# Final combine phase: ring of four groups staged in the expert-weight area, in-place totals, and the last normalisation split between VectorE and ScalarE

A Trainium2 kernel in raw Bass, reviewed for correctness before it was run.

## The reference

~~~python
import numpy as np
import jax
import jax.numpy as jnp
def _softmax(x, axis=-1):
    return jax.nn.softmax(x, axis=axis)
def _gelu(x):
    return jax.nn.gelu(x, approximate=True)
def _silu(x):
    return jax.nn.silu(x)
def _sigmoid(x):
    return jax.nn.sigmoid(x)
def _layernorm(x, axis=-1, eps=1e-05):
    m = jnp.mean(x, axis=axis, keepdims=True)
    v = jnp.var(x, axis=axis, keepdims=True)
    return (x - m) / jnp.sqrt(v + eps)
def _scatter_add(tgt, idx, src, axis=0):
    return tgt.at[idx].add(src)
def _segment_sum(src, seg, n):
    return jax.ops.segment_sum(src, seg, n)
kernel_name = 'mk_seq_postln_d1_jaxref_r4_c726ed'
def setup_inputs(seed: int=0):
    np.random.seed(seed)
    _w = jnp.asarray
    def _L0_attn_setup():
        import jax, jax.numpy as jnp
        import numpy as np
        HIDDEN = 256
        HEADS = 16
        HEAD_DIM = HIDDEN // HEADS
        MAX_SEQ = 512
        def _rope_tables():
            inv_freq = 1.0 / 10000.0 ** (jnp.arange(0, HEAD_DIM, 2, dtype=jnp.float32) / HEAD_DIM)
            t = jnp.arange(MAX_SEQ, dtype=jnp.float32)
            freqs = t[:, None] * inv_freq[None, :]
            return (jnp.cos(freqs), jnp.sin(freqs))
        key = jax.random.key(seed)
        k1, k2, k3 = jax.random.split(key, 3)
        x = jax.random.normal(k1, (2, 512, HIDDEN), dtype=jnp.float32)
        qkv_w = jax.random.normal(k2, (HIDDEN, 3 * HIDDEN), dtype=jnp.float32) * 0.02
        qkv_b = jnp.zeros((3 * HIDDEN,), dtype=jnp.float32)
        out_w = jax.random.normal(k3, (HIDDEN, HIDDEN), dtype=jnp.float32) * 0.02
        out_b = jnp.zeros((HIDDEN,), dtype=jnp.float32)
        return {'x': x, 'qkv_w': qkv_w, 'qkv_b': qkv_b, 'out_w': out_w, 'out_b': out_b}
    _L0_attn_in = _L0_attn_setup()
    def _L0_ffn_setup():
        import jax, jax.numpy as jnp
        import numpy as np
        TOP_K = 2
        EPS = 1e-05
        def layer_norm(x, g, b):
            mu = jnp.mean(x, axis=-1, keepdims=True)
            var = jnp.mean(jnp.square(x - mu), axis=-1, keepdims=True)
            return (x - mu) * jax.lax.rsqrt(var + EPS) * g + b
        key = jax.random.key(seed)
        ks = jax.random.split(key, 12)
        B, S, D, F, E = (2, 512, 256, 1024, 8)
        std = 0.02
        return {'x': jax.random.normal(ks[0], (B, S, D), jnp.float32), 'g1': jnp.ones((D,), jnp.float32), 'be1': jnp.zeros((D,), jnp.float32), 'mix_w': jax.random.normal(ks[1], (D, D), jnp.float32) * std, 'mix_b': jnp.zeros((D,), jnp.float32), 'g2': jnp.ones((D,), jnp.float32), 'be2': jnp.zeros((D,), jnp.float32), 'router_w': jax.random.normal(ks[2], (D, E), jnp.float32) * std, 'w1': jax.random.normal(ks[3], (E, D, F), jnp.float32) * std, 'b1': jnp.zeros((E, F), jnp.float32), 'w2': jax.random.normal(ks[4], (E, F, D), jnp.float32) * std, 'b2': jnp.zeros((E, D), jnp.float32)}
    _L0_ffn_in = _L0_ffn_setup()
    _d = {'L0_attn_x': _L0_attn_in['x'], 'L0_attn_qkv_w': _L0_attn_in['qkv_w'], 'L0_attn_qkv_b': _L0_attn_in['qkv_b'], 'L0_attn_out_w': _L0_attn_in['out_w'], 'L0_attn_out_b': _L0_attn_in['out_b'], 'L0_ffn_g1': _L0_ffn_in['g1'], 'L0_ffn_be1': _L0_ffn_in['be1'], 'L0_ffn_mix_w': _L0_ffn_in['mix_w'], 'L0_ffn_mix_b': _L0_ffn_in['mix_b'], 'L0_ffn_g2': _L0_ffn_in['g2'], 'L0_ffn_be2': _L0_ffn_in['be2'], 'L0_ffn_router_w': _L0_ffn_in['router_w'], 'L0_ffn_w1': _L0_ffn_in['w1'], 'L0_ffn_b1': _L0_ffn_in['b1'], 'L0_ffn_w2': _L0_ffn_in['w2'], 'L0_ffn_b2': _L0_ffn_in['b2']}
    _x0 = _d['L0_attn_x']
    _d['L0_attn_x'] = jax.random.normal(jax.random.fold_in(jax.random.key(seed), 1), (2, 2048, 256), dtype=_x0.dtype)
    del _x0
    return _d
def reference(L0_attn_x, L0_attn_qkv_w, L0_attn_qkv_b, L0_attn_out_w, L0_attn_out_b, L0_ffn_g1, L0_ffn_be1, L0_ffn_mix_w, L0_ffn_mix_b, L0_ffn_g2, L0_ffn_be2, L0_ffn_router_w, L0_ffn_w1, L0_ffn_b1, L0_ffn_w2, L0_ffn_b2):
    def _L0_attn_ref(x, qkv_w, qkv_b, out_w, out_b):
        import jax, jax.numpy as jnp
        import numpy as np
        HIDDEN = 256
        HEADS = 16
        HEAD_DIM = HIDDEN // HEADS
        MAX_SEQ = 512
        def _rope_tables():
            inv_freq = 1.0 / 10000.0 ** (jnp.arange(0, HEAD_DIM, 2, dtype=jnp.float32) / HEAD_DIM)
            t = jnp.arange(MAX_SEQ, dtype=jnp.float32)
            freqs = t[:, None] * inv_freq[None, :]
            return (jnp.cos(freqs), jnp.sin(freqs))
        b, s, _ = x.shape
        qkv = x @ qkv_w + qkv_b
        qkv = qkv.reshape(b, s, HEADS, 3 * HEAD_DIM).transpose(0, 2, 1, 3)
        q, k, v = jnp.split(qkv, 3, axis=-1)
        cos_tab, sin_tab = _rope_tables()
        cos = cos_tab[:HEADS][None, :, None, :]
        sin = sin_tab[:HEADS][None, :, None, :]
        def rot(u):
            u1 = u[..., :HEAD_DIM // 2]
            u2 = u[..., HEAD_DIM // 2:]
            return jnp.concatenate([u1 * cos - u2 * sin, u2 * cos + u1 * sin], axis=-1)
        q = rot(q)
        k = rot(k)
        scores = jnp.einsum('bhqd,bhkd->bhqk', q, k) / HEAD_DIM ** 0.5
        attn = jax.nn.softmax(scores.astype(jnp.float32), axis=-1).astype(scores.dtype)
        out = jnp.einsum('bhqk,bhkd->bhqd', attn, v)
        out = out.transpose(0, 2, 1, 3).reshape(b, s, HEADS * HEAD_DIM)
        return out @ out_w + out_b
    def _L0_ffn_ref(x, g1, be1, mix_w, mix_b, g2, be2, router_w, w1, b1, w2, b2):
        import jax, jax.numpy as jnp
        import numpy as np
        TOP_K = 2
        EPS = 1e-05
        def layer_norm(x, g, b):
            mu = jnp.mean(x, axis=-1, keepdims=True)
            var = jnp.mean(jnp.square(x - mu), axis=-1, keepdims=True)
            return (x - mu) * jax.lax.rsqrt(var + EPS) * g + b
        res = x
        n = layer_norm(x, g1, be1)
        x = res + n + (n @ mix_w + mix_b)
        res = x
        n = layer_norm(x, g2, be2)
        B, S, D = n.shape
        E = w1.shape[0]
        flat = n.reshape(-1, D)
        probs = jax.nn.softmax(flat @ router_w, axis=-1)
        topw, topi = jax.lax.top_k(probs, TOP_K)
        combine = jnp.sum(jax.nn.one_hot(topi, E, dtype=flat.dtype) * topw[..., None], axis=1)
        h = jax.nn.silu(jnp.einsum('td,edf->tef', flat, w1) + b1)
        y = jnp.einsum('tef,efd->ted', h, w2) + b2
        out = jnp.einsum('te,ted->td', combine, y)
        return res + out.reshape(B, S, D)
    x = L0_attn_x
    x = _layernorm(x + _L0_attn_ref(x, L0_attn_qkv_w, L0_attn_qkv_b, L0_attn_out_w, L0_attn_out_b), axis=-1)
    x = _layernorm(x + _L0_ffn_ref(x, L0_ffn_g1, L0_ffn_be1, L0_ffn_mix_w, L0_ffn_mix_b, L0_ffn_g2, L0_ffn_be2, L0_ffn_router_w, L0_ffn_w1, L0_ffn_b1, L0_ffn_w2, L0_ffn_b2), axis=-1)
    return x
_drawn_inputs = setup_inputs
def setup_inputs(seed=0):
    import zlib
    import numpy as np
    out = dict(_drawn_inputs(seed))
    spreads = {'L0_attn_qkv_b': (0.0, 0.1),
     'L0_attn_out_b': (0.0, 0.1),
     'L0_ffn_g1': (1.0, 0.2),
     'L0_ffn_be1': (0.0, 0.1),
     'L0_ffn_mix_b': (0.0, 0.1),
     'L0_ffn_g2': (1.0, 0.6),
     'L0_ffn_be2': (0.0, 0.8),
     'L0_ffn_b1': (0.0, 0.8),
     'L0_ffn_b2': (0.0, 0.8)}
    factors = {'L0_attn_qkv_w': 8.0, 'L0_ffn_router_w': 5.081, 'L0_ffn_w1': 6.157, 'L0_ffn_w2': 5.835}
    for name, (base, spread) in spreads.items():
        noise = np.random.default_rng([zlib.crc32(name.encode()), seed]).standard_normal(out[name].shape)
        drawn = base * np.exp(spread * noise) if base else spread * noise
        out[name] = jnp.asarray(drawn.astype(out[name].dtype))
    for name, factor in factors.items():
        out[name] = (out[name] * factor).astype(out[name].dtype)
    return out
~~~

## The kernel before

This version passed the check below.

Parts that the change does not touch are left out, as marked.

~~~python
import concourse.bass as bass
from concourse import mybir
from contextlib import ExitStack
F32 = mybir.dt.float32
BF16 = mybir.dt.bfloat16
I32 = mybir.dt.int32
U32 = mybir.dt.uint32
ALU = mybir.AluOpType
ACT = mybir.ActivationFunctionType
AX = mybir.AxisListType
B, S, D = 2, 2048, 256
H, HD = 16, 16
E, F = 8, 1024
P = 128
BH = B * H
T = B * S
NT = T // P
KT = S // P
QC = S // 512
KC = D // P
GT = 4
GROUPS = NT // GT
PARTS = 3
Q_ORDER = (0, 0, 0, 1, 1, 2)
K_ORDER = (0, 1, 2, 0, 1, 0)
ROWS = HD * len(Q_ORDER)
ROWS_M = ROWS + PARTS
EPS = 1e-5
GAP = 110.0
REGION = T + P
ROW = D + 2
TILES = 72
class Mem:
    def __init__(self, nc, stack):
        self.nc, self.stack = nc, stack
    def sb(self, name, shape, dtype):
        return self.stack.enter_context(self.nc.sbuf_tensor(name, shape, dtype))
    def ps(self, name, shape, dtype=F32):
        return self.stack.enter_context(self.nc.psum_tensor(name, shape, dtype))
    def sem(self, name):
        return self.stack.enter_context(self.nc.semaphore(name))
# ... lines 42 to 48 left out
def constants(nc, dram, keep):
    with ExitStack() as stack:
# ... lines 51 to 58 left out
        with nc.Block() as block:
            @block.sync
            def _(sp):
                sp.wait_ge(zeroed, 1)
                sp.dma_start(b_in[0:lines, :], dram["b1"].rearrange("e (c p) -> (e c) p", p=P)
                             ).then_inc(loaded, 16)
            @block.tensor
            def _(pe):
                pe.wait_ge(filled, 4)
                pe.wait_ge(loaded, 16)
                nc.tensor.transpose(p_b[:, :], b_in[:, :], keep["identity"][:, :]).then_inc(turned, 1)
            @block.vector
# ... lines 71 to 75 left out
            def _(pool):
                for tile in (keep["identity"], keep["identity16"]):
                    nc.gpsimd.memset(tile[:, :], 0.0).then_inc(filled, 1)
                pool.wait_ge(filled, 2)
                for tile in (keep["identity"], keep["identity16"]):
                    nc.gpsimd.affine_select(out=tile[:, :], in_=tile[:, :], compare_op=ALU.not_equal, fill=1.0,
                                            base=0, pattern=[[-1, P]], channel_multiplier=1).then_inc(filled, 1)
def project(nc, dram, keep, hi_all, squares, key_sum):
    with ExitStack() as stack:
# ... lines 85 to 117 left out
        with nc.Block() as block:
            def store_parts(sp, b, c):
                for ft in range(4):
# ... lines 121 to 123 left out
                    sp.dma_start(dram["qk"][ft // 2][0, rows, cols], hi_all[:, ft, bass.ds(b * S + c * 512, 512)]
                                 ).then_inc(stored[ft], 16)
                    sp.dma_start(dram["qk"][ft // 2][1:, rows, cols].rearrange("t r n -> r t n"), lower[:, ft, :, :]
                                 ).then_inc(stored[ft], 16)
            @block.sync
            def _(sp):
# ... lines 130 to 147 left out
                for i in range(4):
                    sp.wait_ge(stored[i], 32 * (GROUPS + 1))
            @block.vector
            def _(dve):
# ... lines 152 to 198 left out
            def _(act):
                act.sem_inc(xT_ready[0], 1)
                act.wait_ge(bias_ready, 1)
                with act.Fori(0, B) as b:
                    for c in range(QC):
# ... lines 204 to 206 left out
                        for ft in range(5):
                            if ft < 4:
# ... lines 209 to 212 left out
                                nc.scalar.activation(hi, p_qk[ft][:, :], ACT.Identity, bias=bias_qk[:, ft:ft + 1],
                                                     accum_out=total).then_inc(hi_ready, 1)
                            if ft > 0:
                                at = b * (4 * QC) + 4 * c + ft - 1
                                act.wait_ge(rest_ready, at + 1 + 4)
                                act.wait_ge(stored[ft - 1], b * (32 * QC) + 32 * c + 32)
                                nc.scalar.activation(lower[:, ft - 1, 0, :], rest[:, ft - 1, :], ACT.Identity
                                                     ).then_inc(mid_ready, 1)
# ... lines 221 to 232 left out
            def _(pe):
# ... lines 234 to 238 left out
                with pe.Fori(0, B) as b:
                    for c in range(QC):
# ... lines 241 to 255 left out
                        for i in range(2):
# ... lines 257 to 262 left out
                            last.then_inc(v_done, 1)
def load_head(engine, dram, bh, q_rows, k_rows, loaded):
    for n, (part_q, part_k) in enumerate(zip(Q_ORDER, K_ORDER)):
        rows = slice(n * HD, (n + 1) * HD)
        engine.dma_start(q_rows[rows, :], dram["qk"][0][part_q, bass.ds(bh * HD, HD), :]).then_inc(loaded, 16)
        engine.dma_start(k_rows[rows, :], dram["qk"][1][part_k, bass.ds(bh * HD, HD), :]).then_inc(loaded, 16)
def maxima(nc, dram, keep):
    with ExitStack() as stack:
# ... lines 271 to 289 left out
        with nc.Block() as block:
            @block.sync
            def _(sp):
                wide = sp.value_load(keep["wide"][0:1, 0:1], min_val=0, max_val=P)
                with sp.If(wide > 0):
                    sp.sem_inc(stored, 16)
                    sp.sem_inc(parts_turned, 1)
                    with sp.Fori(0, BH) as bh:
# ... lines 298 to 300 left out
                        sp.dma_start(dram["negmax"][bass.ds(bh, 1), :, :].rearrange("o t (a n) -> (o t a) n", n=P),
                                     turned[:, :]).then_inc(stored, 16)
                    sp.wait_ge(stored, 16 * (BH + 1))
            @block.tensor
            def _(pe):
                wide = pe.value_load(keep["wide"][0:1, 0:1], min_val=0, max_val=P)
                with pe.If(wide > 0):
                    with pe.Fori(0, BH) as bh:
                        pe.wait_ge(loaded, (bh + 1) * (16 * 12))
                        for qt in range(KT):
                            if qt >= 2:
# ... lines 312 to 322 left out
            def _(dve):
                wide = dve.value_load(keep["wide"][0:1, 0:1], min_val=0, max_val=P)
                with dve.If(wide > 0):
                    nc.vector.memset(columns[:, :], 0.0)
                    with dve.Fori(0, BH) as bh:
# ... lines 328 to 339 left out
                        dve.wait_ge(parts_turned, bh + 2)
                        dve.wait_ge(stored, bh * 16 + 16)
                        nc.vector.tensor_copy(turned[:, :], p_turn[0:PARTS * KT, :]).then_inc(row_ready, 1)
def bounds(nc, dram, keep, hi_all, squares, key_sum):
    with ExitStack() as stack:
        m = Mem(nc, stack)
        R = 32 * B
# ... lines 347 to 360 left out
        zeroed = m.sem("bd_zeroed")
        step = m.sem("bd_step")
        mean_ready = m.sem("bd_mean_ready")
        k_normed = m.sem("bd_k_normed")
# ... lines 365 to 370 left out
        counted = m.sem("bd_counted")
        stored = m.sem("bd_stored")
        with nc.Block() as block:
            @block.gpsimd
            def _(pool):
                nc.gpsimd.memset(select[:, :, :], 1.0).then_inc(filled, 1)
                for kc in range(KC):
                    pool.wait_ge(filled, 2 * kc + 1)
                    nc.gpsimd.affine_select(out=select[:, kc, :], in_=select[:, kc, :], compare_op=ALU.is_ge,
                                            fill=0.0, base=P * kc, pattern=[[-HD, 32]], channel_multiplier=1
                                            ).then_inc(filled, 1)
                    pool.wait_ge(filled, 2 * kc + 2)
                    nc.gpsimd.affine_select(out=select[:, kc, :], in_=select[:, kc, :], compare_op=ALU.is_ge,
                                            fill=0.0, base=HD - 1 - P * kc, pattern=[[HD, 32]],
                                            channel_multiplier=-1).then_inc(filled, 1)
# ... lines 386 to 388 left out
            def _(sp):
                sp.wait_ge(zeroed, 1)
                sp.dma_start(dram["negmax"][:, 1:, :].rearrange("h t n -> h (t n)"), zeros[:, :]).then_inc(stored, 16)
                sp.wait_ge(mid_ready, 1)
                for b in range(B):
                    sp.dma_start(dram["negmax"][b * H:(b + 1) * H, 0, :], negmid[32 * b:32 * b + H, :]
                                 ).then_inc(stored, 16)
                sp.wait_ge(stored, 16 * (1 + B))
            @block.tensor
            def _(pe):
# ... lines 399 to 420 left out
                act.wait_ge(q_normed, B)
                nc.scalar.activation(bound[:, :], p_q[0:R, :], ACT.Sqrt, scale=longest[:, 0:1]
                                     ).then_inc(bound_ready, 1)
            @block.vector
            def _(dve):
                v = nc.vector
                steps = Chain(dve, step)
                v.memset(zeros[:, :].bitcast(U32), 0).then_inc(zeroed, 1)
                v.memset(ones[:, :], 1.0)
                v.memset(widest[:, :], 0.0)
                steps.then(v.tensor_reduce(mean[:, :, :], key_sum[:, :, :].rearrange("p k (b c) -> p k b c", b=B),
                                           AX.X, ALU.add))
                steps.then(v.tensor_scalar(mean[:, :, :], mean[:, :, :], -0.5 / S, None, ALU.mult))
                dve.wait_ge(selected, 1)
                for kc in range(KC):
                    for b in range(B):
                        last = v.tensor_scalar(key_mean[:, kc, b, :], select[:, kc, :], mean[:, kc, b:b + 1], None,
                                               ALU.mult)
                last.then_inc(mean_ready, 1)
                dve.wait_ge(k_normed, B)
                v.tensor_reduce(longest[:, :], p_k[0:R, :], AX.X, ALU.max).then_inc(longest_ready, 1)
                dve.wait_ge(bound_ready, 1)
                dve.wait_ge(averaged, B)
                v.scalar_tensor_tensor(negmid[:, :], bound[:, :], -0.5, p_k[0:R, :], ALU.mult, ALU.add
                                       ).then_inc(mid_ready, 1)
                steps.then(v.scalar_tensor_tensor(bound[:, :], p_k[0:R, :], 2.0, bound[:, :], ALU.mult, ALU.add))
                steps.then(v.tensor_reduce(widest[0:R, :], bound[:, :], AX.X, ALU.max))
                v.tensor_scalar(narrow[:, :], widest[:, :], GAP, None, ALU.is_le).then_inc(narrow_ready, 1)
                dve.wait_ge(counted, 1)
                v.tensor_scalar(keep["wide"][:, :], p_q[:, 0:1], -1.0, float(P), ALU.mult, ALU.add
                                ).then_inc(keep["wide_ready"], 1)
def inverse_root(dve, steps, out, var, w):
    v, half, y = dve, w["half"], out
    v.tensor_scalar(half, var, -0.5, None, ALU.mult)
    steps.then(v.tensor_scalar(w["bits"], var.bitcast(I32), 1, None, ALU.logical_shift_right))
    steps.then(v.tensor_scalar(y.bitcast(I32), w["bits"], -1.0, float(0x5F3759DF), ALU.mult, ALU.add))
    for _ in range(2):
        steps.then(v.tensor_tensor(w["t"], y, y, ALU.mult))
        steps.then(v.tensor_tensor(w["t"], w["t"], half, ALU.mult))
        steps.then(v.scalar_tensor_tensor(y, w["t"], 1.5, y, ALU.add, ALU.mult))
    steps.then(v.tensor_tensor(w["t"], y, y, ALU.mult))
    steps.then(v.tensor_tensor(w["t"], w["t"], half, ALU.mult))
    steps.then(v.scalar_tensor_tensor(w["t"], w["t"], 0.5, y, ALU.add, ALU.mult))
    steps.then(v.tensor_tensor(y, y, w["t"], ALU.add))
ROOT_STEPS = 2 + 2 * 3 + 4
LN_STEPS = 1 + 3 + ROOT_STEPS + 1 + 1
def layer_norm(dve, steps, out, inp, w):
    for a in range(GT):
        last = dve.bn_stats(w["stats"][:, a, :], inp[:, a, :])
    steps.then(last)
    stats = w["stats"]
    dve.tensor_tensor(w["mean2"], stats[:, :, 1], stats[:, :, 4], ALU.add)
    dve.scalar_tensor_tensor(w["var"], stats[:, :, 2], D * EPS, stats[:, :, 5], ALU.add, ALU.add)
    steps.then(dve.tensor_tensor(w["apart"], stats[:, :, 1], stats[:, :, 4], ALU.subtract))
    steps.then(dve.scalar_tensor_tensor(w["apart"], w["apart"], 0.25, w["apart"], ALU.mult, ALU.mult))
    steps.then(dve.scalar_tensor_tensor(w["var"], w["var"], 1.0 / D, w["apart"], ALU.mult, ALU.add))
    inverse_root(dve, steps, w["rstd"], w["var"], w)
    steps.then(dve.scalar_tensor_tensor(w["shift"], w["mean2"], -0.5, w["rstd"], ALU.mult, ALU.mult))
    for a in range(GT):
        last = dve.tensor_scalar(out[:, a, :], inp[:, a, :], w["rstd"][:, a:a + 1], w["shift"][:, a:a + 1],
                                 ALU.mult, ALU.add)
    steps.then(last)
def norm_scratch(m, name):
    w = {"stats": m.sb(name + "_stats", [P, GT, 6], F32),
         "bits": m.sb(name + "_bits", [P, GT], I32)}
    for n in ("var", "apart", "mean2", "rstd", "shift", "half", "t"):
        w[n] = m.sb(f"{name}_{n}", [P, GT], F32)
    return {n: t[tuple(slice(None) for _ in t.shape)] for n, t in w.items()}
def attend_and_route(nc, dram, keep):
    G3 = 3
    QUAD = 4
    UNITS = H // QUAD
    CHUNKS = KT * QUAD
    NG = -(-CHUNKS // G3)
    RING = 4
    NB = UNITS * NG
    JOBS0, JOBS = UNITS - 1, 16
    assert NB % RING == 0
    with ExitStack() as stack:
        m = Mem(nc, stack)
        k_rows = keep["w1_place"][:, :].bitcast(BF16).rearrange("p (h n) -> p h n", h=H)
        probs_at = BH * KT * HD
        q_at = probs_at + RING * G3 * 512
        probs = keep["w2_place"][:, probs_at:q_at].rearrange("p (r n) -> p r n", r=RING)
        q_rows = [keep["w2_place"][:, q_at + u * 1024:q_at + (u + 1) * 1024].bitcast(BF16)
                  .rearrange("p (h n) -> p h n", h=QUAD) for u in range(2)]
        v_one = [m.sb(f"at_v{u}", [P, QUAD, KT, 2 * HD], F32) for u in range(2)]
        o_sb = [m.sb(f"at_o{u}", [P, 512], F32) for u in range(2)]
        rden = m.sb("at_rden", [P, GT, QUAD], F32)
        attn = m.sb("at_attn", [P, GT, D], F32)
        p_s = [m.ps(f"at_s{i}", [P, G3 * 512]) for i in range(2)]
        p_o = m.ps("at_po", [P, 512])
        small = m.ps("at_small", [P, 512])
        out_w = m.sb("rt_out_w", [P, KC, D], F32)
        mix_w = m.sb("rt_mix_w", [P, KC, D], F32)
        router_w = m.sb("rt_router_w", [P, KC, E], F32)
        rows = {n: m.sb("rt_" + n, [P, D], F32) for n in ("out_b", "g1", "be1", "mix_b", "g2", "be2")}
        x_in = m.sb("rt_x_in", [P, GT, D], F32)
        x1 = m.sb("rt_x1", [P, GT, D], F32)
        norm1 = m.sb("rt_norm1", [P, GT, D], F32)
        total = m.sb("rt_total", [P, GT, D], F32)
        x2 = m.sb("rt_x2", [P, GT, D], F32)
        sent_rows = m.sb("rt_sent_rows", [P, 2, GT, ROW], F32)
        turned = m.sb("rt_turned", [P, KC, 512], F32)
        w = norm_scratch(m, "rt_ln")
        logit = m.sb("rt_logit", [P, GT, E], F32)
        lmax = m.sb("rt_lmax", [P, GT], F32)
# ... lines 528 to 567 left out
        carry_ready = m.sem("rt_carry_ready")
        step = m.sem("rt_step")
        x_biased = m.sem("rt_x_biased")
        norm1_ready = m.sem("rt_norm1_ready")
        total_ready = m.sem("rt_total_ready")
        x2_ready = m.sem("rt_x2_ready")
        kept = m.sem("rt_kept")
        kept_stored = m.sem("rt_kept_stored")
        norm2_ready = m.sem("rt_norm2_ready")
# ... lines 577 to 588 left out
        STEPS = 3 * LN_STEPS + 19
# ... lines 590 to 595 left out
        with nc.Block() as block:
            @block.sync
            def _(sp):
                def load_k(b, q):
                    for n, part in enumerate(K_ORDER):
                        src = dram["qk"][1][part, (b * H + q * QUAD) * HD:(b * H + (q + 1) * QUAD) * HD, :]
                        sp.dma_start(k_rows[n * HD:(n + 1) * HD, q * QUAD:(q + 1) * QUAD, :],
                                     src.rearrange("(h w) n -> w h n", w=HD)).then_inc(loaded_k[q], 16)
                def load_q(b, c, q, unit):
                    u = q % 2
                    sp.wait_ge(scored, unit * NG + NG)
                    cols = bass.ds(c * 512, 512)
                    for n, part in enumerate(Q_ORDER):
                        src = dram["qk"][0][part, (b * H + q * QUAD) * HD:(b * H + (q + 1) * QUAD) * HD, cols]
                        sp.dma_start(q_rows[u][n * HD:(n + 1) * HD, :, :],
                                     src.rearrange("(h w) n -> w h n", w=HD)).then_inc(loaded_q[u], 16)
                    sp.dma_start(q_rows[u][ROWS:ROWS_M, :, :],
                                 dram["negmax"][b * H + q * QUAD:b * H + (q + 1) * QUAD, :, cols]
# ... lines 614 to 628 left out
                for dst, src in ((out_w, "out_w"), (mix_w, "mix_w"), (router_w, "router_w")):
                    sp.dma_start(dst[:, :, :], dram[src].rearrange("(s p) n -> p s n", p=P)).then_inc(loaded_w, 16)
                for name in rows:
                    sp.dma_start(rows[name][:, :], dram[name].partition_broadcast(P)).then_inc(loaded_w, 16)
# ... lines 633 to 654 left out
                for q in range(UNITS):
                    if q == UNITS - 1:
                        sp.wait_ge(v_copied, GROUPS * UNITS)
                        load_w("w2", range(w2_on_v))
                    sp.wait_ge(scored, 2 * NG + (GROUPS - 1) * NB + (q + 1) * NG)
                    load_w("w1", range(q * w1_on_quad, (q + 1) * w1_on_quad))
                sp.wait_ge(weighed, GROUPS * NB + 2 * NG)
                load_w("w2", range(w2_on_v, E))
                sp.wait_ge(ended, 1)
# ... lines 664 to 668 left out
                sp.wait_ge(padded, 32 * E)
                sp.wait_ge(sent, GROUPS + 1)
            @block.gpsimd
            def _(pool):
# ... lines 673 to 677 left out
                def route(i, q):
# ... lines 679 to 683 left out
                    if q == 1:
# ... lines 685 to 691 left out
                        nc.gpsimd.tensor_tensor(total[:, :, :], x1[:, :, :], x2[:, :, :], ALU.add
                                                ).then_inc(kept, 1)
                        pool.wait_ge(norm2_ready, i + 1)
                        nc.gpsimd.tensor_tensor(sent_rows[:, 1, :, 0:D], x2[:, :, :], spread("be2"), ALU.add
# ... lines 696 to 745 left out
            def _(act):
# ... lines 747 to 757 left out
                def keep_sum(i):
                    act.wait_ge(kept, i + 2)
                    act.dma_start(dram["kept"][bass.ds(i * 512, 512), :].rearrange("(a p) n -> p a n", p=P),
                                  total[:, :, :]).then_inc(kept_stored, 16)
                def router(i):
                    act.wait_ge(shifted, i + 1)
# ... lines 764 to 768 left out
                router(GROUPS - 1)
                act.wait_ge(kept_stored, 16 * (GROUPS + 1))
            @block.tensor
            def _(pe):
# ... lines 773 to 794 left out
                def turn_out(i, q, job):
# ... lines 796 to 800 left out
                    last.then_inc(small_done, 1)
                def turn(src, kc, job):
                    pe.wait_ge(small_read, job + 1)
                    for a in range(GT):
# ... lines 805 to 886 left out
            def _(dve):
# ... lines 888 to 907 left out
                def route(i, q, steps, job):
# ... lines 909 to 911 left out
                    def add_total(out):
                        for half in range(2):
                            job.arrived()
                            tiles = slice(2 * half, 2 * half + 2)
                            v.tensor_tensor(out[:, tiles, :], small[:, :].rearrange("p (a n) -> p a n", a=2),
                                            total[:, tiles, :], ALU.add).then_inc(small_read, 1)
                        dve.wait_ge(small_read, job.first + job.n + 1)
                    if q == 0:
                        turned_half(0)
                        turned_half(1)
                        dve.wait_ge(x_biased, i + 2)
                        dve.wait_ge(kept, i + 1)
                        add_total(x1)
                        layer_norm(v, steps, x1, x1, w)
# ... lines 926 to 929 left out
                    if q == 1:
# ... lines 931 to 937 left out
                        layer_norm(v, steps, sent_rows[:, 0, :, 0:D], x2, w)
                        dve.wait_ge(kept, i + 2)
                        steps.then(v.tensor_tensor(x2[:, :, :], sent_rows[:, 0, :, 0:D], spread("g2"), ALU.mult))
                        v.tensor_tensor(sent_rows[:, 0, :, 0:D], x2[:, :, :], spread("be2"), ALU.add
# ... lines 942 to 1045 left out
def experts(nc, dram, keep, kept):
    FC = F // P
    RING = 6
    with ExitStack() as stack:
# ... lines 1050 to 1076 left out
        with nc.Block() as block:
            @block.sync
            def _(sp):
                def load(turn, r):
                    i = turn * RING + r
                    row = sp.value_load(keep["tile_row"][0:1, bass.ds(i, 1)], min_val=0, max_val=E * REGION - P)
# ... lines 1083 to 1093 left out
            def _(pool):
                pool.sem_inc(y_free, RING)
                with pool.Fori(0, TILES // RING) as turn:
                    for r in range(RING):
                        i = turn * RING + r
                        pool.wait_ge(y_ready, i + 3)
                        pool.wait_ge(y_free, i + RING)
                        nc.gpsimd.tensor_tensor(spare[:, 0:1], y[:, r % 2, 0:1], y[:, r % 2, 1:2], ALU.add
                                                ).then_inc(y_seen, 1)
                        nc.gpsimd.indirect_dma_start(
                            out=dram["rows_out"], in_=y[:, r % 2, :], in_offset=None,
                            out_offset=bass.IndirectOffsetOnAxis(ap=x_in[:, r, D:D + 1].bitcast(U32), axis=0)
                        ).then_inc(scattered, 16)
                        pool.wait_ge(scattered, i * 16 + 16)
                        pool.wait_ge(y_seen, i + 1)
                        nc.gpsimd.tensor_tensor(spare[:, 1:2], y[:, r % 2, 0:1], y[:, r % 2, 1:2], ALU.add
                                                ).then_inc(y_free, 1)
            @block.scalar
            def _(act):
                act.sem_inc(h_ready, 4)
                with act.Fori(0, TILES // RING) as turn:
                    for r in range(RING):
                        i, u = turn * RING + r, r % 2
                        act.wait_ge(y_done, i + 1)
                        act.wait_ge(b1_ready, i + 1)
                        for fc in range(FC):
                            act.wait_ge(hidden, i * 2 + 1 + fc // (FC // 2))
                            last = nc.scalar.activation(hT[:, u, fc, :], p_h[u][:, fc, :], ACT.Silu,
                                                        bias=b1_now[:, r, fc:fc + 1])
                            if fc % (FC // 2) == FC // 2 - 1:
                                last.then_inc(h_ready, 1)
            @block.vector
            def _(dve):
                v = nc.vector
                def fetch(turn, r, i):
                    e = dve.value_load(keep["tile_expert"][0:1, bass.ds(i, 1)], min_val=0, max_val=E - 1)
                    dve.wait_ge(x_turned, i + 1)
# ... lines 1131 to 1140 left out
                fetch(None, 2, 2)
                def tile(turn, r, is_last):
                    i, u = turn * RING + r, r % 2
                    if not (is_last and r >= RING - 3):
                        dve.wait_ge(hidden, i * 2 + 4)
                        fetch(turn, (r + 3) % RING, i + 3)
                    e = dve.value_load(keep["tile_expert"][0:1, bass.ds(i, 1)], min_val=0, max_val=E - 1)
                    dve.wait_ge(y_done, i + 3)
# ... lines 1149 to 1154 left out
                dve.wait_ge(loaded_b2, 16)
                with dve.Fori(0, TILES // RING - 1) as turn:
                    for r in range(RING):
                        tile(turn, r, False)
                for r in range(RING):
                    tile(TILES // RING - 1, r, True)
            @block.tensor
            def _(pe):
                def turn_x(turn, r, i, first=False):
                    pe.wait_ge(loaded_x[r], turn * 16 + 16)
                    if not first:
                        pe.wait_ge(xT_ready, i)
                    for kc in range(KC):
                        last = nc.tensor.transpose(p_x[:, kc, :], x_in[:, r, kc * P:(kc + 1) * P], identity[:, :])
                    last.then_inc(x_turned, 1)
                def hide(u, i):
                    pe.wait_ge(xT_ready, i + 1)
                    pe.wait_ge(w1_ready, i + 1)
                    pe.wait_ge(h_ready, i * 2 + 2)
                    for fc in range(FC):
                        for kc in range(KC):
                            last = nc.tensor.matmul(p_h[u][:, fc, :], w1_now[:, u, kc, fc * P:(fc + 1) * P],
                                                    xT[:, u, kc, :], start=(kc == 0), stop=(kc == KC - 1))
                        if fc % (FC // 2) == FC // 2 - 1:
                            last.then_inc(hidden, 1)
                def reduce(u, i):
                    e = pe.value_load(keep["tile_expert"][0:1, bass.ds(i, 1)], min_val=0, max_val=E - 1)
                    pe.wait_ge(y_ready, i + 1)
                    for fc in range(FC):
                        pe.wait_ge(h_ready, i * 2 + 5 + fc // (FC // 2))
                        last = nc.tensor.matmul(p_y[u][:, 0:D], hT[:, u, fc, :],
                                                w2[:, bass.ds(e, 1), fc, :].rearrange("p o n -> p (o n)"),
                                                start=(fc == 0), stop=(fc == FC - 1))
                    last.then_inc(y_done, 1)
                def tile(turn, r, is_last):
                    i, u = turn * RING + r, r % 2
                    if not (is_last and r == RING - 1):
                        hide(1 - u, i + 1)
                    if not (is_last and r >= RING - 3):
                        turn_x(turn + (r + 3) // RING, (r + 3) % RING, i + 3)
                    reduce(u, i)
                pe.sem_inc(y_done, 2)
                turn_x(0, 0, 0, first=True)
                turn_x(0, 1, 1)
                hide(0, 0)
                turn_x(0, 2, 2)
                pe.wait_ge(keep["loaded_w2"], 16 * E)
                with pe.Fori(0, TILES // RING - 1) as turn:
                    for r in range(RING):
                        tile(turn, r, False)
                for r in range(RING):
                    tile(TILES // RING - 1, r, True)
def combine(nc, dram, keep, kept):
    with ExitStack() as stack:
        m = Mem(nc, stack)
        got = m.sb("cb_got", [P, 2, 2, GT, D], F32)
        half = m.sb("cb_half", [P, 2, GT, D], F32)
        total = m.sb("cb_total", [P, GT, D], F32)
        out = m.sb("cb_out", [P, 2, GT, D], F32)
        w = norm_scratch(m, "cb_ln")
        loaded = [m.sem(f"cb_loaded{u}") for u in range(2)]
        halved = m.sem("cb_halved")
        added = m.sem("cb_added")
        step = m.sem("cb_step")
        stored = [m.sem(f"cb_stored{u}") for u in range(2)]
        STEPS = LN_STEPS
        out_rows = dram["out"].rearrange("b s c -> (b s) c")
        with nc.Block() as block:
            @block.sync
            def _(sp):
                sp.sem_inc(added, 2)
                with sp.Fori(0, GROUPS // 2) as pair:
                    for u in range(2):
                        g = pair * 2 + u
                        sp.wait_ge(added, g + 1)
                        for n, src in enumerate((dram["rows_out"][bass.ds(g * 512, 512), :],
                                                 dram["rows_out"][bass.ds(g * 512 + T, 512), :])):
                            sp.dma_start(got[:, u, n, :, :], src.rearrange("(a p) n -> p a n", p=P)
                                         ).then_inc(loaded[u], 16)
            @block.gpsimd
            def _(pool):
                pool.wait_ge(keep["loaded_kept"], 16)
                with pool.Fori(0, GROUPS // 2) as pair:
                    for u in range(2):
                        pool.wait_ge(added, pair * 2 + u + 1)
                        pool.wait_ge(loaded[u], pair * 32 + 32)
                        nc.gpsimd.tensor_tensor(half[:, u, :, :], kept[:, bass.ds((pair * 2 + u) * GT, GT), :],
                                                got[:, u, 0, :, :], ALU.add
                                                ).then_inc(halved, 1)
            @block.vector
            def _(dve):
                v = nc.vector
                with dve.Fori(0, GROUPS // 2) as pair:
                    for u in range(2):
                        g = pair * 2 + u
                        steps = Chain(dve, step, g * STEPS)
                        dve.wait_ge(halved, g + 1)
                        v.tensor_tensor(total[:, :, :], half[:, u, :, :], got[:, u, 1, :, :], ALU.add
                                        ).then_inc(added, 1)
                        dve.wait_ge(added, g + 3)
                        dve.wait_ge(stored[u], pair * 16 + 16)
                        layer_norm(v, steps, out[:, u, :, :], total, w)
                        assert steps.n == STEPS, steps.n
            @block.scalar
            def _(act):
                for u in range(2):
                    act.sem_inc(stored[u], 16)
                with act.Fori(0, GROUPS // 2) as pair:
                    for u in range(2):
                        g = pair * 2 + u
                        act.wait_ge(step, (g + 1) * STEPS)
                        act.dma_start(out_rows[bass.ds(g * 512, 512), :].rearrange("(a p) n -> p a n", p=P),
                                      out[:, u, :, :]).then_inc(stored[u], 16)
                for u in range(2):
                    act.wait_ge(stored[u], 16 * (GROUPS // 2 + 1))
def program(nc, dram):
    with ExitStack() as stack:
        m = Mem(nc, stack)
        keep = {
            "identity": m.sb("identity", [P, P], F32),
            "identity16": m.sb("identity16", [P, P], BF16),
            "ends": m.sb("ends", [P, E], I32),
            "tile_expert": m.sb("tile_expert", [P, TILES], I32),
            "tile_row": m.sb("tile_row", [P, TILES], I32),
            "wide": m.sb("wide", [P, 1], I32),
            "wide_ready": m.sem("wide_ready"),
            "loaded_w1": m.sem("loaded_w1"),
            "loaded_w2": m.sem("loaded_w2"),
            "loaded_kept": m.sem("loaded_kept"),
            "b1": m.sb("b1_turned", [P, E, F // P], F32),
            "w1_place": m.sb("w1_place", [P, E * KC * F], F32),
            "w2_place": m.sb("w2_place", [P, E * F // P * D], F32),
        }
        keep["w1"] = keep["w1_place"][:, :].rearrange("p (e s n) -> p e s n", e=E, s=KC)
        keep["w2"] = keep["w2_place"][:, :].rearrange("p (e s n) -> p e s n", e=E, s=F // P)
        keep["v_all"] = keep["w2_place"][:, 0:BH * KT * HD].rearrange("p (h a w) -> p h a w", h=BH, a=KT)
        constants(nc, dram, keep)
        with ExitStack() as first:
            f = Mem(nc, first)
            hi_all = keep["w1_place"][:, 0:2 * T].bitcast(BF16).rearrange("p (k n) -> p k n", k=4)
            squares = keep["w1_place"][:, 2 * T:4 * T].bitcast(BF16).rearrange("p (k n) -> p k n", k=4)
            key_sum = f.sb("key_sum", [P, KC, GROUPS], F32)
            project(nc, dram, keep, hi_all, squares, key_sum)
            bounds(nc, dram, keep, hi_all, squares, key_sum)
        maxima(nc, dram, keep)
        attend_and_route(nc, dram, keep)
        with ExitStack() as last:
            kept = Mem(nc, last).sb("kept_rows", [P, NT, D], F32)
            experts(nc, dram, keep, kept)
            combine(nc, dram, keep, kept)
_NAMES = {'x': 'L0_attn_x', 'qkv_w': 'L0_attn_qkv_w', 'qkv_b': 'L0_attn_qkv_b', 'out_w': 'L0_attn_out_w',
          'out_b': 'L0_attn_out_b', 'g1': 'L0_ffn_g1', 'be1': 'L0_ffn_be1', 'mix_w': 'L0_ffn_mix_w',
          'mix_b': 'L0_ffn_mix_b', 'g2': 'L0_ffn_g2', 'be2': 'L0_ffn_be2', 'router_w': 'L0_ffn_router_w',
          'w1': 'L0_ffn_w1', 'b1': 'L0_ffn_b1', 'w2': 'L0_ffn_w2', 'b2': 'L0_ffn_b2'}
def _trig_table():
    import numpy as np
    inv_freq = (1.0 / 10000.0 ** (np.arange(0, HD, 2, dtype=np.float32) / np.float32(HD))).astype(np.float32)
    angle = np.arange(H, dtype=np.float32)[:, None] * inv_freq[None, :]
    return np.stack([np.cos(angle), np.sin(angle)]).astype(np.float32).reshape(-1)
def kernel(**inputs):
# ... lines 1315 to 1323 left out
    for name, a in arrays.items():
        dram[name[3:]] = nc.dram_tensor(name, a.shape, _mybir.dt.from_np(a.dtype), kind="ExternalInput").ap()
    dram["out"] = nc.dram_tensor("out_0", (B, S, D), F32, kind="ExternalOutput").ap()
    dram["qk"] = [nc.dram_tensor(f"{n}_parts", (PARTS, BH * HD, S), BF16, kind="Internal").ap() for n in "qk"]
    dram["negmax"] = nc.dram_tensor("negmax", (BH, PARTS, S), BF16, kind="Internal").ap()
    dram["rows_in"] = nc.dram_tensor("rows_in", (E * REGION, ROW), F32, kind="Internal").ap()
    dram["rows_out"] = nc.dram_tensor("rows_out", (2 * T + E * P, D), F32, kind="Internal").ap()
    dram["kept"] = nc.dram_tensor("kept", (T, D), F32, kind="Internal").ap()
# ... lines 1332 to 1335 left out
~~~

## The change

The last phase adds each token's two expert rows to its kept row, layer-normalises the sum and stores it. The change deepens its pipeline from two groups to four by staging loaded rows in `w1_place`, whose weights are no longer needed, and by keeping one in-place `total` slot per group. It splits `layer_norm` into `norm_scale`, which computes rstd and shift, and the apply step. In this phase ScalarE now does the apply as an Identity activation, so VectorE can begin the next group sooner.

~~~diff
--- before.py
+++ after.py
@@ -462,10 +462,11 @@
     steps.then(v.tensor_tensor(w["t"], w["t"], half, ALU.mult))
     steps.then(v.scalar_tensor_tensor(w["t"], w["t"], 0.5, y, ALU.add, ALU.mult))
     steps.then(v.tensor_tensor(y, y, w["t"], ALU.add))
 ROOT_STEPS = 2 + 2 * 3 + 4
-LN_STEPS = 1 + 3 + ROOT_STEPS + 1 + 1
-def layer_norm(dve, steps, out, inp, w):
+LN_SCALE_STEPS = 1 + 3 + ROOT_STEPS + 1
+LN_STEPS = LN_SCALE_STEPS + 1
+def norm_scale(dve, steps, inp, w):
     for a in range(GT):
         last = dve.bn_stats(w["stats"][:, a, :], inp[:, a, :])
     steps.then(last)
     stats = w["stats"]
@@ -475,8 +476,10 @@
     steps.then(dve.scalar_tensor_tensor(w["apart"], w["apart"], 0.25, w["apart"], ALU.mult, ALU.mult))
     steps.then(dve.scalar_tensor_tensor(w["var"], w["var"], 1.0 / D, w["apart"], ALU.mult, ALU.add))
     inverse_root(dve, steps, w["rstd"], w["var"], w)
     steps.then(dve.scalar_tensor_tensor(w["shift"], w["mean2"], -0.5, w["rstd"], ALU.mult, ALU.mult))
+def layer_norm(dve, steps, out, inp, w):
+    norm_scale(dve, steps, inp, w)
     for a in range(GT):
         last = dve.tensor_scalar(out[:, a, :], inp[:, a, :], w["rstd"][:, a:a + 1], w["shift"][:, a:a + 1],
                                  ALU.mult, ALU.add)
     steps.then(last)
@@ -1204,70 +1207,75 @@
                         tile(turn, r, False)
                 for r in range(RING):
                     tile(TILES // RING - 1, r, True)
 def combine(nc, dram, keep, kept):
+    RING = 4
     with ExitStack() as stack:
         m = Mem(nc, stack)
-        got = m.sb("cb_got", [P, 2, 2, GT, D], F32)
-        half = m.sb("cb_half", [P, 2, GT, D], F32)
-        total = m.sb("cb_total", [P, GT, D], F32)
-        out = m.sb("cb_out", [P, 2, GT, D], F32)
-        w = norm_scratch(m, "cb_ln")
-        loaded = [m.sem(f"cb_loaded{u}") for u in range(2)]
+        total = m.sb("cb_total", [P, RING, GT, D], F32)
+        w = [norm_scratch(m, f"cb_ln{u}") for u in range(2)]
+        loaded = [m.sem(f"cb_loaded{r}") for r in range(RING)]
         halved = m.sem("cb_halved")
         added = m.sem("cb_added")
         step = m.sem("cb_step")
-        stored = [m.sem(f"cb_stored{u}") for u in range(2)]
-        STEPS = LN_STEPS
+        normed = m.sem("cb_normed")
+        stored = [m.sem(f"cb_stored{r}") for r in range(RING)]
+        got = keep["w1_place"][:, 0:RING * 2 * GT * D].rearrange("p (r n a c) -> p r n a c", r=RING, n=2, a=GT)
         out_rows = dram["out"].rearrange("b s c -> (b s) c")
         with nc.Block() as block:
             @block.sync
             def _(sp):
-                sp.sem_inc(added, 2)
-                with sp.Fori(0, GROUPS // 2) as pair:
-                    for u in range(2):
-                        g = pair * 2 + u
+                sp.sem_inc(added, RING)
+                with sp.Fori(0, GROUPS // RING) as turn:
+                    for r in range(RING):
+                        g = turn * RING + r
                         sp.wait_ge(added, g + 1)
-                        for n, src in enumerate((dram["rows_out"][bass.ds(g * 512, 512), :],
-                                                 dram["rows_out"][bass.ds(g * 512 + T, 512), :])):
-                            sp.dma_start(got[:, u, n, :, :], src.rearrange("(a p) n -> p a n", p=P)
-                                         ).then_inc(loaded[u], 16)
+                        for n in range(2):
+                            sp.dma_start(got[:, r, n, :, :], dram["rows_out"][bass.ds(g * 512 + n * T, 512), :]
+                                         .rearrange("(a p) n -> p a n", p=P)).then_inc(loaded[r], 16)
             @block.gpsimd
             def _(pool):
                 pool.wait_ge(keep["loaded_kept"], 16)
-                with pool.Fori(0, GROUPS // 2) as pair:
-                    for u in range(2):
-                        pool.wait_ge(added, pair * 2 + u + 1)
-                        pool.wait_ge(loaded[u], pair * 32 + 32)
-                        nc.gpsimd.tensor_tensor(half[:, u, :, :], kept[:, bass.ds((pair * 2 + u) * GT, GT), :],
-                                                got[:, u, 0, :, :], ALU.add
-                                                ).then_inc(halved, 1)
+                with pool.Fori(0, GROUPS // RING) as turn:
+                    for r in range(RING):
+                        g = turn * RING + r
+                        pool.wait_ge(loaded[r], turn * 32 + 32)
+                        pool.wait_ge(stored[r], turn * 16 + 16)
+                        nc.gpsimd.tensor_tensor(total[:, r, :, :], kept[:, bass.ds(g * GT, GT), :],
+                                                got[:, r, 0, :, :], ALU.add).then_inc(halved, 1)
             @block.vector
             def _(dve):
                 v = nc.vector
-                with dve.Fori(0, GROUPS // 2) as pair:
-                    for u in range(2):
-                        g = pair * 2 + u
-                        steps = Chain(dve, step, g * STEPS)
+                with dve.Fori(0, GROUPS // RING) as turn:
+                    for r in range(RING):
+                        g = turn * RING + r
+                        steps = Chain(dve, step, g * LN_SCALE_STEPS)
                         dve.wait_ge(halved, g + 1)
-                        v.tensor_tensor(total[:, :, :], half[:, u, :, :], got[:, u, 1, :, :], ALU.add
+                        dve.wait_ge(normed, g + 1)
+                        v.tensor_tensor(total[:, r, :, :], total[:, r, :, :], got[:, r, 1, :, :], ALU.add
                                         ).then_inc(added, 1)
-                        dve.wait_ge(added, g + 3)
-                        dve.wait_ge(stored[u], pair * 16 + 16)
-                        layer_norm(v, steps, out[:, u, :, :], total, w)
-                        assert steps.n == STEPS, steps.n
+                        dve.wait_ge(added, g + RING + 1)
+                        norm_scale(v, steps, total[:, r, :, :], w[r % 2])
+                        assert steps.n == LN_SCALE_STEPS, steps.n
             @block.scalar
             def _(act):
-                for u in range(2):
-                    act.sem_inc(stored[u], 16)
-                with act.Fori(0, GROUPS // 2) as pair:
-                    for u in range(2):
-                        g = pair * 2 + u
-                        act.wait_ge(step, (g + 1) * STEPS)
+                for r in range(RING):
+                    act.sem_inc(stored[r], 16)
+                act.sem_inc(normed, 2)
+                with act.Fori(0, GROUPS // RING) as turn:
+                    for r in range(RING):
+                        g = turn * RING + r
+                        act.wait_ge(step, (g + 1) * LN_SCALE_STEPS)
+                        for a in range(GT):
+                            last = nc.scalar.activation(total[:, r, a, :], total[:, r, a, :], ACT.Identity,
+                                                        bias=w[r % 2]["shift"][:, a:a + 1],
+                                                        scale=w[r % 2]["rstd"][:, a:a + 1])
+                        last.then_inc(normed, 1)
+                        act.wait_ge(normed, g + 3)
                         act.dma_start(out_rows[bass.ds(g * 512, 512), :].rearrange("(a p) n -> p a n", p=P),
-                                      out[:, u, :, :]).then_inc(stored[u], 16)
-                for u in range(2):
-                    act.wait_ge(stored[u], 16 * (GROUPS // 2 + 1))
+                                      total[:, r, :, :]).then_inc(stored[r], 16)
+                for r in range(RING):
+                    act.wait_ge(stored[r], 16 * (GROUPS // RING + 1))
 def program(nc, dram):
     with ExitStack() as stack:
         m = Mem(nc, stack)
         keep = {
~~~

## The check

The check is the build for the chip, then a run in the instruction-level simulator with its race detector on. The run must end, and the outputs must be finite and agree with the reference within bounds. The ways it can end:

A. it passes
B. a data race: two accesses to the same memory (SBUF, PSUM or DRAM) that nothing orders, a PSUM bank conflict among them
C. a semaphore race: a wait that different increments can meet, or an increment or clear that is not ordered with a wait and can change what the wait sees
D. deadlock or hang: instructions wait on each other for ever, whether the build finds the cycle, the simulator stops, or the run times out
E. NaN or inf turns up in an output or on the way
F. wrong values: finite, but they differ from the reference by more than the check allows
G. a read of memory that was never written or still holds another tile's data, or an access out of bounds
H. the build refuses the kernel: no space, an operand or instruction that the hardware rules do not allow, or a check of the builder such as low-precision accumulation
I. the chip stops the program with an error

## The review, before the run

Constants: `NT` = 32, `GROUPS` = 8, `RING` = 4, so each `Fori` makes 2 trips and g runs from 0 to 7.

**`got` in `w1_place`.** It takes 4·2·4·256 = 8192 of 16384 floats, so the slice fits and the rearrange gives c = 256. The old contents are expert weights, read in `experts` inside an earlier `nc.Block()`. The only thing separating those reads from the new `dma_start(got[...])` is the block boundary. The program already depends on that boundary: `project` fills `hi_all` in this place for `bounds`, and `load_k` later overwrites it. The old `cb_got` likewise came from space that `experts` had released. No later phase needs `w1`.

**`got` reuse.** SP issues g = 0..3 on the initial `sem_inc(added, RING)`. For g = 4 it needs `added` ≥ 5, which is the VectorE add of group 0. That add waited for `halved`, so the Pool read of half 0 is covered too. `loaded[r]` rises by 32 per turn and Pool waits for `turn * 32 + 32`, both DMAs in full. The next pair on that semaphore is issued only after that wait, through `halved` and `added`. VectorE's read of half 1 is ordered through Pool's wait and `halved`.

**`total[r]`.** The sequence is Pool write, VectorE in-place add, `bn_stats`, ScalarE in-place apply, store DMA.
- Pool to VectorE: `wait_ge(halved, g + 1)`.
- Add to `bn_stats`: `added` reaches 4 + g + 1, which matches `g + RING + 1`.
- `bn_stats` to ScalarE: the step chain.
- ScalarE to DMA: `wait_ge(normed, g + 3)`. The count is 2 + (g + 1), raised on the last of four in-order activations, the pattern `h_ready` already uses.
- DMA to the next Pool write: `stored[r]` ≥ `turn * 16 + 16`, that is 16 from the initial increment and 32 after the first store. The final wait, 16·3, equals the initial 16 plus two stores.

**Scratch `w[r % 2]`.** ScalarE reads rstd and shift of group g while VectorE may be working on g + 1 in the other set. Before group g, VectorE waits for `normed` ≥ g + 1. With the initial 2, that means group g − 2 has been applied, the last user of the same set. Since 4 is even, r % 2 equals g % 2.

**Step count.** `norm_scale` has 1 (stats) + 3 + 12 + 1 = 17 chained steps. The root part is 2 + 6 + 4 = 12. This equals `LN_SCALE_STEPS`, and the assert checks it. ScalarE waits for `(g + 1) * 17`, whose last step writes shift; rstd is earlier in the chain. `layer_norm` still has 18 steps, so `3 * LN_STEPS + 19` in the attention phase is unaffected.

**Deadlock.** Dependencies go from SP to Pool, VectorE, ScalarE and then the store. Back edges reach only earlier groups: four back for `added` and `stored`, two back for `normed`. ScalarE's initial increments come before any wait of its own. There is no cycle.

**Semaphore ambiguity.** `added` mixes SP's 4 with VectorE's increments, but VectorE cannot add before SP has issued its loads. Each `stored[r]` has one DMA in flight. `normed` is raised only by ScalarE. No wait can be met by the wrong increment.

**Operands and numerics.** The skill page "ScalarE: Activation LUTs" gives func(scale·in + bias) with per-partition pointer operands, so Identity computes x·rstd + shift, the same formula as the `tensor_scalar` it replaces. Input and output patterns are identical, so the in-place use is elementwise. All operands are fp32 in SBUF from partition 0, and PSUM is not used here.

**Bounds and space.** The last `rows_out` row read is 7·512 + 4096 + 511 = 8191, inside 2T + E·P. `kept` ends at tile 32. The large combine buffers shrink from 36 KiB to 16 KiB per partition. The 12 semaphores pose no problem.

The place deserving least trust is the reuse of `w1_place` across the phase boundary, because no explicit wait guards it. The earlier phases rest on the same boundary.

Chances: A 93%, B 2.5%, C 1%, D 1%, E 0.3%, F 1%, G 0.5%, H 0.5%, I 0.2%.

Forecast: A.

## The result

The version passed the check.

## Which parts matter

Each of these was run through the same check:

- the change without its part at lines 1225 to 1233 (from `sp.sem_inc(added, 2)`) of the kernel before: deadlocked ("DeadlockException: Deadlock detected! / simulate(): machine quiescent with 13 timeline(s) still parked — deadlock: /   core 0 I-10243: parked on SemWait { wait: SyncWait { sync_type: semaphore, id: 213, ant_name: Some("cb_added"), wait_mode: sem_ge_reg, wait_value: None, wait_reg: Some("SP_tmp_9253") }, receive_overhead_ns: 0 }")

## Why

The run passed with the race detector on, so the orderings below held there. The one ablation shown takes back SP's whole part, its initial count in `added` and its slot indices together.

**`added` and the four slots.** SP raises `added` by 4 with `sp.sem_inc(added, RING)`. VectorE adds 1 per group. After the add of group g the count is 4 + g + 1, exactly what `dve.wait_ge(added, g + RING + 1)` asks. SP's `sp.wait_ge(added, g + 1)` lets groups 0 to 3 through on the initial 4, and holds group 4 until 5, the add of group 0. That add read `got[:, r, 1]` and had waited for `halved`, which Pool raises after reading `got[:, r, 0]`. A reload therefore cannot overtake either reader.

**The run with the old SP loop deadlocked.** There SP raises `added` by 2 and fills only slots 0 and 1, while the other engines use the new code.
- VectorE adds group 0 and `added` becomes 3. The next wait in its stream asks for 0 + 4 + 1 = 5. The only further increments are VectorE's own adds, which come after that wait.
- SP passes groups 0, 1 and 2 on the values 1, 2 and 3. It stops at group 3, which needs 4. This fits the printed entry, a register wait on `cb_added` with `SP_tmp_9253`; the message does not name the trip.
- Pool serves slots 0 and 1, then waits at `pool.wait_ge(loaded[r], turn * 32 + 32)` for r = 2, which the old loop never raises.
- ScalarE waits for `step` ≥ 17, which VectorE cannot finish.

SP and ScalarE thus wait for VectorE, whose next increment of `added` lies behind its own wait. Pool independently waits for a load that SP's old loop does not contain. The initial count must match the wait constant, and the producer's slot indices must match the consumers'; the run does not separate the two.

**`total[r]` in place.** Pool writes, VectorE adds, ScalarE scales, and a DMA stores from the same bytes. The order is `halved`, then `added` and the step chain, then `normed`, then `stored[r]`. The old Pool wait on `added` is gone, but `pool.wait_ge(stored[r], turn * 16 + 16)` subsumes it: in turn 1 it needs 32, the initial 16 plus the store of turn 0, and that store came after every earlier use of the slot. Without this wait Pool could overwrite rows that the store still reads (not run).

**Scratch sets.** ScalarE reads `rstd` and `shift` after VectorE has gone on. `dve.wait_ge(normed, g + 1)`, with the initial 2, means group g − 2 has been applied before its set is rewritten. With one set and the same count, group 1 could replace the values ScalarE needs for group 0 (not run).

**Step count.** `LN_SCALE_STEPS` is 1 + 3 + 12 + 1 = 17, and the 17th step writes `shift`. The assert guards the VectorE count. ScalarE's wait uses the same constant. Waiting on `LN_STEPS` would ask for 18 after 17 increments at group 0 (not run).

**Numerics.** `ACT.Identity` with scale `rstd` and bias `shift` computes the same x·rstd + shift as the replaced `tensor_scalar`. The outputs agreed within bounds.

The evidence does not isolate the other parts. The reuse of `w1_place` has no wait of its own against the expert reads. The pass is consistent with the boundary between blocks ordering them, but no run removed that boundary. The body of `Chain` is not printed either.

## On a chip

The pass does not show whether the deeper ring and the move of the final scaling to ScalarE save time, since no timing is printed. The Trainium skill's page "ScalarE: Activation LUTs" gives each per-partition pointer operand an added cost of about 93 ns per ACTIVATE, and this code passes two to each of the four activations per group. How the phase boundary before the reuse of `w1_place` behaves on a chip rests on nothing shown.

## The review in hindsight

The forecast was right. The deciding step was counting `added`, `normed` and `stored[r]` with their initial increments over both turns: "`added` reaches 4 + g + 1, which matches `g + RING + 1`". The deadlock without the new SP part is consistent with this: with an initial 2 the count stops at 3 while VectorE wants 5. That run also took back the slot indices, so that nothing loads slot 2, for which Pool waits.

The deadlock paragraph was also sound. It said the back edges are "four back for `added` and `stored`, two back for `normed`", and each distance matches the initial credit (for `stored[r]`, one store on each of four slots). It could have added that VectorE's wait after its add needs its constant to equal SP's initial increment; here both are `RING`.

The place named for least trust, the phase boundary before `w1_place` is reloaded, was reasonable. The ablation shown does not test it.

## What to carry to other kernels

When a ring is deepened, list every place its depth appears, among them the initial increment, the producer's slot indices, each wait that includes the initial credit, and the final drain. Here keeping the producer's old depth of 2 beside consumers written for 4 deadlocked, because one engine waited for a count that only its own later instructions could raise, and another for a load that was never issued. When a buffer is made in-place across several engines, follow one slot from its first write to the end of its store, and check that the wait before its reuse comes after all of these.
